# A change to a kernel

A Trainium2 kernel in raw Bass for eight cores. Each change is traced through the code before it is run; then its result is given, and at the end why.

## The inputs

From the reference program:

~~~python
kernel_name = 'mk_decoder_preln_d1_seqx_r8_33bf95'
~~~

The reference program's inputs, by name, type and shape, before any split over the cores:

~~~text
x: float32 [16, 56, 256]
ctx_2048: float32 [16, 1500, 256]
L0_attn_W_Q: float32 [16, 256, 128]
L0_attn_W_K: float32 [16, 256, 128]
L0_attn_W_V: float32 [16, 256, 128]
L0_attn_W_O: float32 [16, 128, 256]
L0_attn_b_Q: float32 [16, 128]
L0_attn_b_K: float32 [16, 128]
L0_attn_b_V: float32 [16, 128]
L0_attn_b_O: float32 [256]
L0_xattn_ln_w: float32 [256]
L0_xattn_ln_b: float32 [256]
L0_xattn_wq: float32 [2048, 256]
L0_xattn_wq_scale: float32 []
L0_xattn_q_in_scale: float32 [256]
L0_xattn_wqx: float32 [2048, 256]
L0_xattn_wqx_scale: float32 []
L0_xattn_qx_in_scale: float32 [256]
L0_xattn_wk: float32 [1024, 256]
L0_xattn_wk_scale: float32 []
L0_xattn_k_in_scale: float32 [256]
L0_xattn_wv: float32 [1024, 256]
L0_xattn_wv_scale: float32 []
L0_xattn_v_in_scale: float32 [256]
L0_xattn_w_kv_x: float32 [2048, 256]
L0_xattn_qln_w: float32 [128]
L0_xattn_qln_b: float32 [128]
L0_xattn_kln_w: float32 [128]
L0_xattn_kln_b: float32 [128]
L0_xattn_qxln_w: float32 [128]
L0_xattn_qxln_b: float32 [128]
L0_xattn_kxln_w: float32 [128]
L0_xattn_kxln_b: float32 [128]
L0_xattn_wproj: float32 [256, 4096]
L0_xattn_proj_w_scale: float32 []
L0_xattn_proj_in_scale: float32 []
L0_xattn_proj_smooth: float32 [4096]
L0_ffn_norm_w: float32 [256]
L0_ffn_gate_w: float32 [16, 256]
L0_ffn_gate_b: float32 [16]
L0_ffn_w1: float32 [16, 512, 256]
L0_ffn_b1: float32 [16, 512]
L0_ffn_w2: float32 [16, 256, 256]
L0_ffn_b2: float32 [16, 256]
~~~

## The kernel

This version passes the check below. Parts that the changes do not touch are left out, as marked.

~~~python
from collections import namedtuple
from contextlib import ExitStack
import numpy as np
import concourse.bass as bass
from concourse import mybir
F32 = mybir.dt.float32
F32R = mybir.dt.float32r
BF16 = mybir.dt.bfloat16
U16 = mybir.dt.uint16
ALU = mybir.AluOpType
ACT = mybir.ActivationFunctionType
AX_X = mybir.AxisListType.X
AX_XY = mybir.AxisListType.XY
NCORES = 8
B_ALL, S, C = 16, 56, 256
B = B_ALL // NCORES
SC = 1500
NH, G, D = 16, 8, 128
HPG = NH // G
KC = C // 128
# ... lines 21 to 24 left out
TT_C, NT_C = 125, 12
E, I, TOPK = 16, 256, 4
# ... lines 27 to 33 left out
V_QLW, V_QLB, V_KLW, V_KLB, V_QXLW, V_QXLB, V_KXLW, V_KXLB = 14, 15, 16, 17, 18, 19, 20, 21
# ... lines 35 to 42 left out
NA, NX = len(ATTN_CHUNKS), len(X_CHUNKS)
# ... lines 44 to 47 left out
KT_D = 2 * TT_C
ND = SC // KT_D
NLOAD = B * ND
UNITS_N = 4
NU = NLOAD * UNITS_N
NROW = G * NT_C
QN = HPG * S
QR = 128
NM = NH * S // QR
NCHUNK = B * NM
NW = 4
R1, R1_RAW, EARLY = 8, 10, 2
NSLOT, PC = 4, 3
def wait(eng, sem, n):
    if n > 0:
        eng.wait_ge(sem, n)
class Chain:
    def __init__(self, sem):
        self.eng, self.sem, self.n = None, sem, 0
    def on(self, eng):
        self.eng = eng
# ... lines 69 to 73 left out
def quantise(dve, link, out, y, work, m):
# ... lines 75 to 83 left out
    for done in k.w1_lo_done:
        wait(sp, done, e - R1_RAW + 1)
    sp.dma_start(k.w1_raw[e % R1_RAW], k.d_w1[e]).then_inc(k.w1_loaded[e % R1_RAW], 16)
def w1_upper(act, k, e):
    act.wait_ge(k.w1_loaded[e % R1_RAW], 16 * (e // R1_RAW + 1))
    act.activation(k.w1_hi[e % len(k.w1_hi)], k.w1_raw[e % R1_RAW], ACT.Copy).then_inc(k.w1_hi_done, 1)
def w1_lower(eng, k, e, kc):
    eng.wait_ge(k.w1_hi_done, e + 1)
    hi, lo = k.w1_hi[e % len(k.w1_hi)], k.w1_lo[e % len(k.w1_lo)]
    eng.tensor_tensor(lo[:, kc, :], k.w1_raw[e % R1_RAW][:, kc, :], hi[:, kc, :].bitcast(F32),
                      ALU.subtract).then_inc(k.w1_lo_done[kc], 1)
class KeyUnits:
# ... lines 96 to 98 left out
    def at(u):
        n, part = divmod(u, UNITS_N)
# ... lines 101 to 104 left out
    def split(self, n):
        at = slice(n % ND * KT_D, (n % ND + 1) * KT_D)
# ... lines 107 to 113 left out
    def split_hi(self, act, n):
        k = self.k
        act.wait_ge(k.cT_loaded[n % 3], 16 * (n // 3 + 1))
        act.activation(self.split(n)[0], self.stage(n), ACT.Copy).then_inc(k.cT_hi_done, 1)
    def square(self, act, u):
# ... lines 119 to 121 left out
        act.activation(k.sq[u % 4], k.p_keys[u % 2][0:TT_C], ACT.Square, scale=float(D) ** -0.5).then_inc(k.k_squared, 1)
    def split_lo(self, pool, n):
        k = self.k
        hi, lo = self.split(n)
        pool.wait_ge(k.cT_hi_done, n + 1)
        pool.tensor_tensor(lo, self.stage(n), hi.bitcast(F32), ALU.subtract).then_inc(k.cT_lo_done, 1)
# ... lines 128 to 142 left out
    def project(self, pe, u):
        k = self.k
        n, b, t0, half, tile = self.at(u)
        pe.wait_ge(k.cT_lo_done, n + 1)
        if u < UNITS_N:
            pe.wait_ge(k.wk_lo_done, half + 1)
        wait(pe, k.k_squared, u - 1)
        hi, lo = k.cT_hi[b], k.cT_lo[b]
        terms = [(x, w, kc) for kc in range(KC) for x, w in ((hi, k.wk_hi), (hi, k.wk_lo), (lo, k.wk_hi))]
        for i, (x, w, kc) in enumerate(terms):
            ins = pe.matmul(k.p_keys[u % 2][0:TT_C].rearrange("p g e -> p (g e)"), x[:, kc, t0:t0 + TT_C],
                            w[:, kc, half * CH:(half + 1) * CH], start=i == 0, stop=i == len(terms) - 1)
        ins.then_inc(k.k_projected, 1)
    def turn_rows(self, pe, b):
        k = self.k
        pe.wait_ge(k.wk_turn_read, HC)
        pe.wait_ge(k.k_powed, ND * (b + 1))
        pe.transpose(k.p_aux[0:NROW, 0:TT_C], k.krs[:, b, :], k.ident[0:TT_C, 0:TT_C]).then_inc(k.rows_turned, 1)
    def read_rows(self, act, b):
        k = self.k
        act.wait_ge(k.rows_turned, b + 1)
        act.activation(k.rows[:, b, :], k.p_aux[0:NROW, 0:TT_C], ACT.Copy).then_inc(k.rows_read, 1)
    def store_rows(self, sp, b):
        k = self.k
        sp.wait_ge(k.rows_read, b + 1)
        sp.dma_start(k.d_rows[b * G:(b + 1) * G, :].rearrange("g (t p) -> (g t) p", p=TT_C), k.rows[:, b, :]).then_inc(k.rows_stored[b], 16)
    def load_deviations(self, sp, i):
# ... lines 170 to 174 left out
        while row < QR:
            g, at = divmod(QR * m + row, QN)
            n = min(QN - at, QR - row)
            sp.dma_start(k.inv_dev(i)[row:row + n, :], k.d_rows[b * G + g:b * G + g + 1, :].to_broadcast([n, SC])).then_inc(k.dev_loaded[i % 2], 16)
# ... lines 179 to 184 left out
def row_deviation(dve, link, k, ve, var, scale=None):
# ... lines 186 to 208 left out
def in_order(steps):
    return [(name, n) for time, name, n in sorted(steps, key=lambda step: step[0])]
# ... lines 211 to 214 left out
A_UNIT_PARTS = ((16, 1.2, 12.0), (12, 12.0, 22.0))
A_POWER_LAG = 1.0
A_CONTEXT, A_SCALES = {"key_centre": (-2.0, 1.3), "key_hi": (-1.5, 1.4), "key_lo": (-1.4, 1.45)}, 6.4
# ... lines 218 to 222 left out
def spread(*parts):
    return [first + (last - first) * i / count for count, first, last in parts for i in range(count)]
def unit_steps(first, times, lags, power_lag):
    steps = []
    for u, at in enumerate(times, first):
# ... lines 228 to 231 left out
def attention_order():
    steps = [(-3, "turn_x", 0), (A_SCALES, "scales", 0)] + [(time, name, n) for name, times in A_CONTEXT.items() for n, time in enumerate(times)]
    times = spread(*A_UNIT_PARTS)
# ... lines 235 to 244 left out
def attention_phase(nc, k):
    order = attention_order()
    keys = KeyUnits(k)
    with ExitStack() as ctx:
# ... lines 249 to 277 left out
        scored, masked, maxed, signed = sig("scored"), sig("masked"), sig("maxed"), sig("signed")
        exped, inverted, weighed = sig("exped"), sig("inverted"), sig("weighed")
        mixed, mixed_read, summed, added = sig("mixed"), sig("mixed_read"), sig("summed"), k.attended
# ... lines 281 to 287 left out
        def sync(sp):
# ... lines 289 to 303 left out
            sp.dma_start(bo[:], k.d_bo.to_broadcast([T2, C])).then_inc(loaded, 16)
# ... lines 305 to 312 left out
        def scalar(act):
            act.wait_ge(sel_done, 1)
            act.activation(sel, sel_rows[:].unsqueeze(2).to_broadcast([T2, NA, T2]), ACT.Copy).then_inc(sel_ready, 1)
            for step, n in order:
                if step == "turn_x":
                    act.wait_ge(x_turned, 1)
                    act.activation(xT[:], k.tp[:, 0:KC, :], ACT.Copy).then_inc(x_copied, 1)
                if step == "key_hi":
                    act.wait_ge(wk_centred, n + 1)
                    act.activation(wk_half(k.wk_hi, n), wk_half(wk_raw, n), ACT.Copy).then_inc(wk_hi_done, 1)
                if step == "ctx_hi":
                    keys.split_hi(act, n)
                if step == "copy":
# ... lines 326 to 328 left out
                    act.activation(biased[i % 2], k.pj[n % 2], ACT.Copy).then_inc(biased_done, 1)
                if step == "values":
                    act.wait_ge(k.projected, n + 1)
                    wait(act, mixed, n // 3 - 1)
                    act.activation(k.v[n // 3 % 2][:].rearrange("p h e -> p (h e)"), k.pj[n % 2], ACT.Copy).then_inc(v_done, 1)
                if step == "turn_read":
                    j, r = divmod(n, 3)
                    act.wait_ge(turned, turn_use["turn", n] + 1)
                    wait(act, scored, j - 1)
                    act.activation((k.qT, k.kTs)[r][j % 2][:], k.tp, ACT.Copy).then_inc(turned_read, 1)
# ... lines 339 to 347 left out
                if step == "turn_w_read":
                    act.wait_ge(turned, turn_use["turn_w", n] + 1)
                    wait(act, mixed, n)
                    act.activation(k.aT[:], k.tp[0:T2], ACT.Copy).then_inc(turned_read, 1)
                if step == "mix_read":
                    act.wait_ge(mixed, n + 1)
                    wait(act, summed, n)
                    act.activation(zT[:], k.pz, ACT.Copy).then_inc(mixed_read, 1)
                if step == "k_square":
                    keys.square(act, n)
                if step == "keys_turn_read":
# ... lines 359 to 361 left out
                    act.activation(k.wkT[:, 2 * n:2 * n + 2], k.p_aux.rearrange("p (g k c) -> p g k c", g=2, k=KC), ACT.Copy,
                                   scale=k.vec[:, V_KXLW:V_KXLW + 1]).then_inc(wk_turn_read, 1)
# ... lines 364 to 395 left out
        def vector(dve):
# ... lines 397 to 402 left out
            dve.tensor_tensor(b_r[LO_ROW:], b_raw[LO_ROW:], b_r[LO_ROW:].bitcast(F32), ALU.subtract).then_inc(b_ready, 1)
            for step, n in order:
                if step == "key_centre":
# ... lines 406 to 409 left out
                    dve.tensor_tensor(heads, heads, w_mean[:].unsqueeze(3).to_broadcast([128, KC, HC, D]),
                                      ALU.subtract).then_inc(wk_centred, 1)
                if step == "key_lo":
                    dve.wait_ge(wk_hi_done, n + 1)
                    dve.tensor_tensor(wk_half(k.wk_lo, n), wk_half(wk_raw, n), wk_half(k.wk_hi, n).bitcast(F32),
                                      ALU.subtract).then_inc(k.wk_lo_done, 1)
# ... lines 416 to 438 left out
                if step == "mask":
                    s = n % 2
                    dve.wait_ge(scored, n + 1)
# ... lines 442 to 462 left out
        def tensor(pe):
            for step, n in order:
# ... lines 465 to 493 left out
                if step == "score":
                    pe.wait_ge(turned_read, turn_use["turn", 3 * n + 1] + 1)
# ... lines 496 to 498 left out
                    ins.then_inc(scored, 1)
# ... lines 500 to 505 left out
                if step == "mix":
# ... lines 507 to 511 left out
                    ins.then_inc(mixed, 1)
# ... lines 513 to 531 left out
X_HEAD_LAGS = {"score": 2.4, "greatest": 2.9, "exp": 3.1, "sum": 3.1, "weigh": 3.2, "turn_w": 3.8, "turn_w_read": 3.9, "mix": 4.4, "smooth": 5.0, "quantise": 5.9}
X_QUERY_LAGS = {"stats": 0.1, "power": 0.9, "apply": 1.6, "turn": 2.2, "turn_read": 2.3}
X_SPLIT_LAGS = {"query": 3.3, "query_hi": 3.8, "query_lo": 4.0}
# ... lines 535 to 537 left out
X_PART_LAGS = {"ctx_hi": -1.9, "ctx_lo": -1.8}
X_PARTS, X_PART_LOADS = 11, {4: (11,)}
X_TURN = -7.6
X_ROWS_AT = (-NX, 5 * NX)
X_ROWS = {"rows_turn": 1.4, "rows_read": 1.7}
def cross_order():
    steps = [(-NX, "norm_x", 0), (X_TURN, "turn_x", 0)]
    sources = []
    for c, (kind, j) in enumerate(X_CHUNKS):
        if kind not in sources:
            sources += [kind]
            steps += [(c + lag, name, len(sources) - 1) for name, lag in X_SOURCE_LAGS.items()]
        steps += [(c, "project", c)]
        steps += [(c + X_VALUES, "values", c)] if kind == "v" else [(c + lag, name, c) for name, lag in (X_QUERY_LAGS if kind == "x" else X_CHUNK_LAGS).items()]
# ... lines 552 to 558 stand in the diff
    steps += unit_steps(first, times, X_UNIT_LAGS, X_POWER_LAG)
    for n in range(first // UNITS_N, NLOAD):
        steps += [(times[UNITS_N * n - first] + lag, name, n) for name, lag in X_PART_LAGS.items()]
    steps += [(at + lag, name, b) for b, at in enumerate(X_ROWS_AT) for name, lag in X_ROWS.items()]
    return in_order(steps)
def cross_phase(nc, k):
    order = cross_order()
    keys = KeyUnits(k)
    with ExitStack() as ctx:
# ... lines 568 to 573 left out
        xn = sb("xn", [T2, C])
# ... lines 575 to 590 left out
        scored, biased, exped, smoothed = sig("scored"), sig("biased"), sig("exped"), sig("smoothed")
        inverted, weighed, mixed = sig("inverted"), sig("weighed"), sig("mixed")
# ... lines 593 to 615 left out
        def scalar(act):
            for step, n in order:
# ... lines 618 to 635 left out
                if step == "values":
                    half = X_CHUNKS[n][1]
                    act.wait_ge(projected, NA + n + 1)
                    act.activation(k.v[half][:].rearrange("p h e -> p (h e)"), k.pj[n % 2], ACT.Copy).then_inc(v_done, 1)
                if step == "apply":
                    i = norm_n[n]
                    act.wait_ge(shifted_mean, i + 1)
                    if i >= 2:
                        old = [c for c in norm_n if norm_n[c] == i - 2][0]
                        act.wait_ge(turned, turn_use["turn", old] + 1)
                    for h in range(HC):
                        ins = act.activation(k.tok[i % 2][:, h * D:(h + 1) * D], k.pj[n % 2][:, h * D:(h + 1) * D], ACT.Identity,
                                             scale=hrs[:, i % 2, h:h + 1], bias=hsh[:, i % 2, h:h + 1])
                    ins.then_inc(tok_done, 1)
                if step == "turn_read":
                    kind, j = X_CHUNKS[n]
                    ln = X_LN[kind]
                    act.wait_ge(turned, turn_use["turn", n] + 1)
                    src = k.tp
                    if kind == "q":
                        wait(act, scored, j - 1)
# ... lines 657 to 664 left out
                if step == "query_hi":
                    act.wait_ge(q_made, n + 1)
                    act.activation(k.q_hi[:, :, :, n * QN:(n + 1) * QN], q_at(n), ACT.Copy).then_inc(q_hi_done, 1)
# ... lines 668 to 679 left out
                if step == "turn_w_read":
                    act.wait_ge(turned, turn_use["turn_w", n] + 1)
                    wait(act, mixed, n)
                    act.activation(k.aT[:], k.tp[0:T2], ACT.Copy).then_inc(turned_read, 1)
                if step == "smooth":
                    act.wait_ge(mixed, n + 1)
# ... lines 686 to 711 left out
        def vector(dve):
            link = k.in_turn.on(dve)
            for step, n in order:
# ... lines 715 to 717 left out
                if step == "source_q":
                    dve.wait_ge(xy_done, n + 1)
                    quantise(dve, link, xq[:, X_SOURCE[sources[n]]], xy[:, n], xw[:], xm[:]).then_inc(xq_rounded, 1)
# ... lines 721 to 733 left out
                if step == "query_lo":
                    dve.wait_ge(q_hi_done, n + 1)
                    dve.tensor_tensor(k.q_lo[:, :, :, n * QN:(n + 1) * QN], q_at(n), k.q_hi[:, :, :, n * QN:(n + 1) * QN].bitcast(F32),
                                      ALU.subtract).then_inc(k.q_lo_done, 1)
# ... lines 738 to 740 left out
                if step == "greatest":
                    s = n % 2
                    dve.wait_ge(scored, n + 1)
# ... lines 744 to 750 left out
                if step == "quantise":
# ... lines 752 to 754 left out
                    quantise(dve, link, k.core[:, hs, :], y[n % 2][:], yw[:], ym[:]).then_inc(quantised, 1)
                if step == "k_sums":
                    keys.sums(dve, n)
        def tensor(pe):
            for step, n in order:
# ... lines 760 to 787 left out
                if step == "query":
                    before = order[:order.index((step, n))]
                    wait(pe, k.q_lo_done, n - 1)
                    wait(pe, k.rows_read, sum(s == "rows_turn" for s, _ in before))
# ... lines 792 to 796 left out
                    if n % 2 == 0:
                        pe.wait_ge(turned_read, turn_use["turn", chunk_of["x", n // 2]] + 1)
                        for b in range(B):
                            for m in range(NM):
                                if n // 2 * 2 * QN < QR * (m + 1) <= (n // 2 + 1) * 2 * QN:
                                    at = b * NM + m
# ... lines 803 to 810 left out
                if step == "rows_turn":
                    before = order[:order.index((step, n))]
                    wait(pe, k.q_lo_done, sum(s == "query" for s, _ in before))
                    keys.turn_rows(pe, n)
                if step == "score":
                    pe.wait_ge(turned_read, turn_use["turn", chunk_of["q", n]] + 1)
# ... lines 817 to 822 left out
                    ins.then_inc(scored, 1)
# ... lines 824 to 829 left out
                if step == "mix":
# ... lines 831 to 833 left out
                    for h in range(HC):
                        ins = pe.matmul(k.pz[:, h, :], k.v[n // 2][:, HC // HPG * (n % 2) + h // HPG, :], k.aT[:, h, :],
                                        start=True, stop=True)
                    ins.then_inc(mixed, 1)
                if step == "k_project":
                    keys.project(pe, n)
        return Phase(sync, scalar, gpsimd, vector, tensor)
GROUPS = ((0, 1), (2, 3), (4, 5, 6), (7, 8, 9), (10, 11), (12, 13))
SLOT_OF = (0, 1, 2, 3, 0, 1, 2, 3, 1, 2, 0, 1, 2, 3)
GROUP_OF = {i: n for n, group in enumerate(GROUPS) for i in group}
# ... lines 844 to 861 stand in the diff
            return ctx.enter_context(nc.sbuf_tensor(f"c_{name}", shape, dt))
        def sig(name):
            return k.sig(f"c_{name}")
        k.early_at = -(-nc.sbuf_base // 32) * 32
        c_hi, c_lo = sb("c_hi", [TT_C, NT_C, C], F32R), sb("c_lo", [TT_C, NT_C, C], F32R)
        P = [sb(f"P{j}", [QR, SC]) for j in range(2)]
        wv = sb("wv", [128, KC, G * D])
        UT = sb("UT", [128, KC, NM * QR])
        k.early_end = nc.sbuf_base
        mx, ebias = sb("mx", [QR, 2]), sb("ebias", [QR, 2])
        esum, rsum = sb("esum", [QR, 4]), sb("rsum", [QR, 4])
        y, ym, yw = (sb(name, [128, HC * QN], BF16) for name in ("y", "ym", "yw"))
        stage = k.stageT + [sb(f"stage{j}", [128, CH]) for j in range(ND - 3)]
        again = [buffer[:, 0:KC * KT_D].rearrange("p (k t) -> p k t", k=KC) for buffer in stage]
        p_w = [buffer[:].rearrange("p (h c) -> p h c", h=CW) for buffer in stage]
        def chunks_in(buffers):
            parts = []
            for buffer in buffers:
                flat = buffer[:].rearrange("p k n -> p (k n)")
                parts += [flat[:, n * CW * C:(n + 1) * CW * C].rearrange("p (h c) -> p h c", h=CW) for n in range(flat.shape[1] // (CW * C))]
            return parts
        split_at = [chunks_in((k.cT_main[0], k.wk_hi)), chunks_in((k.cT_main[1], k.wk_lo))]
        NPS = len(split_at[0])
        osc = sb("osc", [T2, 1])
        turn_banks = [k.banks[0:TT_C, j, :].rearrange("p (a q) -> p a q", a=4) for j in (6, 7)]
        mix_banks = [k.banks[:, j, :] for j in (0, 1)]
        p_out = k.banks[:, 2, :]
        p_proj = k.banks[0:T2, 3, 0:C]
        wv_loaded, c_hi_done, c_lo_done = sig("wv_loaded"), sig("c_hi_done"), sig("c_lo_done")
        c_loaded = k.c_loaded
        scored, weighted, biased, exped, summed = k.scored, sig("weighted"), sig("biased"), sig("exped"), sig("summed")
        scaled, p_turned, PT_hi_done, PT_lo_done, mixed = sig("scaled"), sig("p_turned"), sig("PT_hi_done"), sig("PT_lo_done"), k.mixed
        UT_done, out_done, smoothed, quantised = sig("UT_done"), k.out_done, sig("smoothed"), sig("quantised")
        stage_loaded, again_hi_done = [sig(f"stage_loaded{j}") for j in range(ND)], sig("again_hi_done")
        again_lo_done = [sig("again_lo_done_pool"), sig("again_lo_done_dve")]
        p_hi_done, p_lo_done = sig("p_hi_done"), [sig("p_lo_done_pool"), sig("p_lo_done_dve")]
        p_used, projected, added = sig("p_used"), sig("projected"), sig("added")
        k.projected_out = added
        def scores(i):
            first = 0 if i in (1, 3) else 3
            return k.banks[:, first:first + 3, 0:SC // 3]
        def p_hi(c):
# ... lines 904 to 911 stand in the diff
        def slots(n):
            places = [SLOT_OF[i] for i in GROUPS[n]]
            return slice(min(places), max(places) + 1)
        def turned_at(i, r):
            return turn_banks[(3 * i + r) % 2]
        def mixed_at(n, kc):
            return mix_banks[kc][:, 0:len(GROUPS[n]) * QR]
        def out_at(n):
            return p_out[:, 0:len(GROUP_HEADS[n]) * QN]
        def heads_of(n):
            first = HPG * GROUP_HEADS[n][0]
            return slice(first, first + HPG * len(GROUP_HEADS[n])), GROUPS[n][0] // NM
        def again_lo(eng, j):
# ... lines 925 to 930 stand in the diff
                sp.dma_start(k.stageC[p % 2], k.d_ctx[p // NPC, :, PC * (p % NPC):PC * (p % NPC + 1), :]).then_inc(c_loaded[p % 2], 16)
            def load_again(j):
                sp.dma_start(again[j], k.d_ctxT[1, :, :, j * KT_D:(j + 1) * KT_D].rearrange("k p t -> p k t")).then_inc(stage_loaded[j], 16)
            def load_deviations(i):
                wait(sp, weighted, i - 1 if i >= 4 else 0)
                keys.load_deviations(sp, i)
            sp.wait_ge(k.q_lo_done, G)
# ... lines 938 to 944 left out
            for j in range(ND):
# ... lines 946 to 957 left out
            for i in range(12, NCHUNK):
                load_deviations(i)
            for c in range(NP):
                if c < NPW:
                    sp.wait_ge(again_lo_done[c % 2], c // 2 + 1)
                if c >= NPW:
                    done, n = p_lo_done[c % 2], (c - NPW) // 2 + 1
                    sp.wait_ge(done, n)
                sp.dma_start(p_w[c % NPW], k.d_proj_w[:, CW * c:CW * (c + 1), :]).then_inc(stage_loaded[c % NPW], 16)
            sp.wait_ge(c_lo_done, B * NPC)
            for e in range(EARLY):
                load_w1(sp, k, e)
# ... lines 970 to 993 stand in the diff
                act.activation(k.PT_hi[0:TT_C, SLOT_OF[i], 4 * r:4 * r + 4, :], turned_at(i, r), ACT.Copy).then_inc(PT_hi_done, 1)
            def mixture(n):
                act.wait_ge(mixed, MIX_STEPS * (n + 1))
                order = sorted(GROUPS[n], key=lambda i: SLOT_OF[i])
                for kc in range(KC):
                    at = 0
                    while at < len(order):
                        run = 1
                        while at + run < len(order) and order[at + run] == order[at] + run:
                            run += 1
                        first = order[at] % NM
                        ins = act.activation(UT[:, kc, first * QR:(first + run) * QR], mixed_at(n, kc)[:, at * QR:(at + run) * QR], ACT.Copy)
                        at += run
                ins.then_inc(UT_done, 1)
            def projection_hi(c):
                act.wait_ge(stage_loaded[c % NPW], 16 * (c // NPW + 2))
                if c == 0:
                    act.wait_ge(scored, 3 * NCHUNK)
# ... lines 1012 to 1065 stand in the diff
            link = k.in_turn.on(dve)
            dve.wait_ge(k.q_lo_done, G)
# ... lines 1068 to 1075 stand in the diff
                wait(dve, p_turned, 3 * (i - 1))
                dve.tensor_tensor_reduce(P[i % 2][:].rearrange("p (a t) -> p a t", a=3), scores(i),
                                         k.inv_dev(i).rearrange("p (a t) -> p a t", a=3), 1.0, NEG, ALU.mult, ALU.max,
                                         mx[:, one]).then_inc(weighted, 1)
                dve.wait_ge(weighted, i + 1)
                link(dve.tensor_scalar(mx[:, one], mx[:, one], offset, None, ALU.add))
# ... lines 1082 to 1094 stand in the diff
                                  ALU.subtract).then_inc(PT_lo_done, 1)
            def quantised_output(n):
                hs, b = heads_of(n)
                count = hs.stop - hs.start
                size = count * S
                dve.wait_ge(out_done, n + 1)
                wait(dve, quantised, n)
                rsm = k.rsm[:, NH + hs.start:NH + hs.stop].unsqueeze(2).to_broadcast([128, count, S])
                dve.tensor_tensor(y[:, 0:size].rearrange("p (h s) -> p h s", h=count), out_at(n).rearrange("p (h s) -> p h s", h=count),
                                  rsm, ALU.mult).then_inc(smoothed, 1)
                dve.wait_ge(smoothed, n + 1)
# ... lines 1106 to 1155 stand in the diff
                    j = 4 * r + a
                    ins = pe.transpose(turned_at(i, r)[:, a, :], P[i % 2][:, j * TT_C:(j + 1) * TT_C], k.ident[:])
                ins.then_inc(p_turned, 1)
            def mix(n, step):
                pe.wait_ge(PT_lo_done, 3 * GROUPS[n][-1] + (MIX_STEP * (step + 1) - 1) // 4 + 1)
                if step == 0:
                    wait(pe, UT_done, n)
                    if n == 0:
                        pe.wait_ge(weighted, 4)
                if GROUPS[n][0] % NM == 0:
                    pe.wait_ge(c_lo_done, NPC * (GROUPS[n][0] // NM) + step + 1)
                for j in range(MIX_STEP * step, MIX_STEP * (step + 1)):
                    for kc in range(KC):
                        for t, (c, p) in enumerate(((c_hi, k.PT_hi), (c_hi, k.PT_lo), (c_lo, k.PT_hi))):
                            ins = pe.matmul(mixed_at(n, kc), c[:, j, kc * 128:(kc + 1) * 128], p[0:TT_C, slots(n), j, :],
                                            start=j == 0 and t == 0, stop=j == NT_C - 1 and t == 2)
                ins.then_inc(mixed, 1)
            def project_out(n):
                pe.wait_ge(UT_done, n + 1)
                wait(pe, smoothed, n)
                if n == 0:
                    pe.wait_ge(wv_loaded, 16)
                for i, g in enumerate(GROUP_HEADS[n]):
                    for kc in range(KC):
                        ins = pe.matmul(out_at(n)[:, i * QN:(i + 1) * QN], wv[:, kc, g * D:(g + 1) * D], UT[:, kc, g * QN:(g + 1) * QN],
                                        start=kc == 0, stop=kc == KC - 1)
                ins.then_inc(out_done, 1)
            def project(c):
                pe.wait_ge(p_lo_done[c % 2], c // 2 + 1)
                if c == 0:
                    pe.wait_ge(weighted, NCHUNK)
                if c >= NP // 2:
                    last = HPG * c - NH + HPG - 1
                    pe.wait_ge(quantised, [n + 1 for n in range(len(GROUPS)) if GROUPS[n][0] >= SECOND and last < heads_of(n)[0].stop][0])
                for t in range(CW):
                    n = CW * c + t
                    x = k.core[:, n, :] if n < NH else k.xout[:, n - NH, :]
                    pe.matmul(p_proj, x, p_hi(c)[:, t, :], start=n == 0, stop=False)
                    ins = pe.matmul(p_proj, x, p_lo(c)[:, t, :], start=False, stop=n == 2 * NH - 1)
                ins.then_inc(p_used if c < NP - 1 else projected, 1)
            pe.wait_ge(k.q_lo_done, G)
            pe.wait_ge(k.quantised, NQUAD)
# ... lines 1198 to 1225 stand in the diff
    BEST = 8
    AHEAD = NPH - 2
    with ExitStack() as ctx:
        def sb(name, shape, dt=F32):
            return ctx.enter_context(nc.sbuf_tensor(f"d_{name}", shape, dt))
        at = [k.early_at]
        def early(name, shape, dt=F32):
            size = int(np.prod(shape[1:])) * 4
            at[0] += size
            assert at[0] <= k.early_end
            return nc.alloc_sbuf_tensor_at(f"d_{name}", shape, dt, offset=at[0] - size)
# ... lines 1237 to 1241 left out
        w2 = [early(f"w2_{j}", [128, NI, C]) for j in range(R2)]
# ... lines 1243 to 1259 left out
        p_gate, py = k.banks[:, 6, :], k.banks[0:T2, 7, :]
# ... lines 1261 to 1263 left out
        w2_loaded += [(sem, 16 * (NQUAD // 2)) for sem in k.wo_loaded] + [(sem, 16 * (B * NT_C // PC // 2)) for sem in k.c_loaded] + [(sig("w2_loaded"), 0)]
# ... lines 1265 to 1273 left out
        mixed, finished = sig("mixed"), sig("finished")
        def sync(sp):
            def load_w2(e):
                wait(sp, mixed, e - R2 + 1)
                sp.dma_start(w2[e % R2][:], k.d_w2[e]).then_inc(w2_loaded[e % R2][0], 16)
            sp.wait_ge(k.mixed, MIX_STEPS * len(GROUPS))
            load_w1(sp, k, EARLY)
            load_w1(sp, k, EARLY + 1)
            sp.wait_ge(k.out_done, len(GROUPS))
# ... lines 1283 to 1298 left out
        def scalar(act):
# ... lines 1300 to 1303 left out
            act.activation(sel[:], sel_rows[:].unsqueeze(2).to_broadcast([128, E, T2]), ACT.Copy).then_inc(sel_ready, 1)
            act.wait_ge(b_loaded, 64)
            act.activation(b_r[:], b_raw[:], ACT.Copy).then_inc(b_copied, 1)
# ... lines 1307 to 1316 left out
            for s in range(E + 1):
                if s + 2 + AHEAD < E:
                    upper(s + 2 + AHEAD)
                if s < E:
                    act.wait_ge(clipped, s + 1)
                    wait(act, acted, s - 1)
                    act.activation(sg[s % 2][:], a[s % 2][:], ACT.Sigmoid, scale=1.702).then_inc(sigmoided, 1)
                if s >= 1:
                    e = s - 1
                    act.wait_ge(act_turned, e + 1)
                    wait(act, mixed, e - 1)
                    act.activation(aT[e % 2][:], turned_at[e % 2], ACT.Copy).then_inc(act_copied, 1)
        def gpsimd(pool):
            pool.wait_ge(k.out_done, len(GROUPS))
# ... lines 1331 to 1338 left out
            pool.tensor_tensor(b_r[LO_ROW:], b_raw[LO_ROW:], b_r[LO_ROW:].bitcast(F32), ALU.subtract).then_inc(b_ready, 1)
# ... lines 1340 to 1342 left out
        def vector(dve):
# ... lines 1344 to 1350 left out
            dve.tensor_tensor(x_lo[:], xT[:], x_hi[:].bitcast(F32), ALU.subtract).then_inc(x_ready, 1)
# ... lines 1352 to 1387 left out
            dve.wait_ge(mixed, E)
            dve.tensor_tensor(k.x[:], py[:, 0:C], k.x[:], ALU.add).then_inc(finished, 1)
        def tensor(pe):
# ... lines 1391 to 1394 left out
            def hidden_layer(e):
                for done in k.w1_lo_done:
                    pe.wait_ge(done, e + 1)
                wait(pe, hid_read, e - NPH + 1)
                terms = [(x, w, kc) for x, w in ((x_hi, k.w1_hi), (x_hi, k.w1_lo), (x_lo, k.w1_hi)) for kc in range(KC)]
# ... lines 1400 to 1407 left out
            def turn(e):
# ... lines 1409 to 1413 left out
            def output_layer(e):
# ... lines 1415 to 1418 left out
                ins.then_inc(mixed, 1)
# ... lines 1420 to 1443 left out
def decoder_layer(nc, d, out):
# ... lines 1445 to 1452 left out
    with ExitStack() as whole:
# ... lines 1454 to 1467 left out
        k.mixed, k.out_done = sig("context_mixed"), sig("context_out_done")
        k.dev_loaded = [sig(f"dev_loaded{j}") for j in range(2)]
        k.scored = sig("context_scored")
# ... lines 1471 to 1473 left out
        k.wo_loaded, k.c_loaded = ([sig(f"{name}_loaded{j}") for j in range(2)] for name in ("wo", "c"))
# ... lines 1475 to 1492 left out
        k.wk_hi, k.wk_lo = (placed(name, [128, KC, G * D], F32R) for name in ("wk_hi", "wk_lo"))
        in_wk = [over(f"inv_dev{j}", under, [128, SC]) for j, under in enumerate(("wk_hi", "wk_lo"))]
        k.q_hi, k.q_lo = (sb(whole, name, [128, KC, B, NH * S], F32R) for name in ("q_hi", "q_lo"))
        k.PT_hi, k.PT_lo = (placed(name, [128, NSLOT, NT_C, QR], F32R) for name in ("PT_hi", "PT_lo"))
# ... lines 1497 to 1503 left out
        k.stageC = [buffer[0:TT_C].rearrange("p j g e -> p (j g e)")[:, 0:PC * C].rearrange("p (t c) -> p t c", t=PC) for buffer in sq]
        k.w1_raw = [buffer[:].rearrange("p j g e -> p (j g e)").rearrange("p (k n) -> p k n", k=KC) for buffer in sq]
        def experts_in(buffer, axes):
            flat, size = buffer[:].rearrange(axes), KC * 2 * I
# ... lines 1508 to 1579 left out
def kernel(**inputs):
# ... lines 1581 to 1583 left out
    at = {n[len("L0_attn_"):]: a for n, a in f.items() if n.startswith("L0_attn_")}
# ... lines 1585 to 1628 left out
~~~

## The check

Each version is built for the chip and then run in the instruction-level simulator with its race detector on. The run must end, and the outputs must be finite and agree with the reference within bounds. A version can fail by a data race, a semaphore race, a deadlock, NaN or inf, wrong values, a read of memory that it has not written, or a refusal by the build. The simulator fills memory that was never written with NaN and refuses most reads of bytes that still belong to an earlier tile.

## Change 1, to the kernel above

~~~diff
--- before.py
+++ after.py
@@ -552,7 +552,7 @@
         steps += [(c + lag, name, j) for name, lag in X_HEAD_LAGS.items()] if kind == "q" else []
         if kind == "x":
             for i in range(2):
-                steps += [(c + i + lag, name, 2 * j + i) for name, lag in X_SPLIT_LAGS.items()]
+                steps += [(c + i / 2 + lag, name, 2 * j + i) for name, lag in X_SPLIT_LAGS.items()]
     steps += [(4 * NX, "offset_read", 0)]
     times = spread(*X_UNIT_PARTS)
     first = NU - len(times)
@@ -844,18 +844,35 @@
 GROUP_HEADS = ((0, 1), (2, 3), (4, 5, 6, 7), (0, 1, 2), (3, 4), (5, 6, 7))
 MIX_STEP = 3
 MIX_STEPS = NT_C // MIX_STEP
-MIX_ROUNDS = {3: (0, 0, 2), 4: (0, 2, 4), 5: (1, 0, 2), 6: (1, 2, 4), 7: (2, 0, 2), 8: (2, 2, 4), 10: (3, 0, 2), 11: (3, 2, 4), 12: (4, 0, 2), 13: (4, 2, 4), 14: (5, 0, 2), 15: (5, 2, 4)}
-OUT_ROUNDS = {5: 0, 7: 1, 9: 2, 12: 3, 14: 4, 16: 5}
-ROUNDS, START = 17, 3
+SECOND = NM
+CW = HPG
+NP = 2 * NH // CW
+NPC = NT_C // PC
+C_SCORE, C_TURN, C_HI, C_LO = (0.0, 0.1, 0.3), (1.05, 1.15, 1.2), (1.06, 1.16, 1.21), (1.07, 1.17, 1.22)
+C_CHUNK_LAGS, C_SCALE = {"soft": 0.5, "exp": 0.6, "sum": 0.65}, (0.7, 0.75, 0.8)
+C_LATE = (0.3, 0.2, 0.1)
+C_MIX, C_MIX_PACE = (2.4, 2.4, 1.4, 1.4, 1.4, 1.4), 0.5
+C_GROUP_LAGS = {"mixture": 1.9, "out": 2.1, "quantise": 2.3}
+C_CONTEXT, C_CONTEXT_LAGS = (-0.3, 0.3, 0.8, 1.3, 8.35, 8.85, 9.35, 9.85), {"ctx_hi": 0.0, "ctx_lo": 0.05}
+C_AGAIN, C_AGAIN_LAGS = (6.1, 6.2, 6.3, 6.4, 6.5, 6.6), {"again_hi": 0.0, "again_lo": 0.05}
+C_SPLIT, C_SPLIT_LAGS = ((4, 13.85, 14.0), (10, 14.3, 15.5), (2, 16.0, 16.2)), {"p_hi": 0.0, "p_lo": 0.05}
+C_PROJECT = ((5, 16.0, 16.4), (11, 16.6, 17.5))
+def context_order():
+    steps = []
+    for i in range(NCHUNK):
+        at = i + (C_LATE[i] if i < len(C_LATE) else 0.0)
+        steps += [(i + lag, "score", (i, t)) for t, lag in enumerate(C_SCORE)]
+        steps += [(at + lag, name, i) for name, lag in C_CHUNK_LAGS.items()]
+        steps += [(at + lag, name, (i, r)) for name, lags in (("scale", C_SCALE), ("turn", C_TURN), ("hi", C_HI), ("lo", C_LO)) for r, lag in enumerate(lags)]
+    for n, group in enumerate(GROUPS):
+        steps += [(group[-1] + C_MIX[n] + C_MIX_PACE * step, "mix", (n, step)) for step in range(MIX_STEPS)]
+        steps += [(group[-1] + C_MIX[n] + lag, name, n) for name, lag in C_GROUP_LAGS.items()]
+    for times, lags in ((C_CONTEXT, C_CONTEXT_LAGS), (C_AGAIN, C_AGAIN_LAGS), (spread(*C_SPLIT), C_SPLIT_LAGS), (spread(*C_PROJECT), {"project": 0.0})):
+        steps += [(time + lag, name, n) for name, lag in lags.items() for n, time in enumerate(times)]
+    return in_order(steps)
 def context_phase(nc, k):
-    NPC = NT_C // PC
-    SECOND = NM
-    CT_ROUND = SECOND - 1
-    C_ROUNDS = {0: (0, 1), 1: (2, 3), 8: (4, 5), 9: (6, 7)}
-    CW, NPW = HPG, ND
-    NP = 2 * NH // CW
-    SPLIT_ROUNDS = {13: (0, 1, 2, 3), 14: (4, 5, 6, 7, 8, 9, 10, 11, 12, 13), 15: (14, 15)}
-    PROJ_ROUNDS = {15: (0, 1, 2, 3, 4), 16: (5, 6, 7, 8, 9, 10, 11, 12, 13, 14, 15)}
+    order = context_order()
+    NPW = ND
     keys = KeyUnits(k)
     with ExitStack() as ctx:
         def sb(name, shape, dt=F32):
@@ -904,8 +921,6 @@
             return split_at[0][c % NPS]
         def p_lo(c):
             return split_at[1][c % NPS]
-        def there(i):
-            return 0 <= i < NCHUNK
         def slot_free(i):
             old = [n for n in range(i) if SLOT_OF[n] == SLOT_OF[i]]
             return MIX_STEPS * (GROUP_OF[old[-1]] + 1) if old else 0
@@ -925,6 +940,9 @@
             at = slice(j * KT_D, (j + 1) * KT_D)
             eng.wait_ge(again_hi_done, j + 1)
             eng.tensor_tensor(k.cT_main[1][:, :, at], again[j], k.cT_main[0][:, :, at].bitcast(F32), ALU.subtract).then_inc(again_lo_done[j % 2], 1)
+        def projection_lo(eng, c):
+            eng.wait_ge(p_hi_done, c + 1)
+            eng.tensor_tensor(p_lo(c), p_w[c % NPW], p_hi(c).bitcast(F32), ALU.subtract).then_inc(p_lo_done[c % 2], 1)
         def sync(sp):
             def load_C(p):
                 wait(sp, c_lo_done, p - 1)
@@ -970,24 +988,18 @@
         def scalar(act):
             def again_hi(j):
                 act.wait_ge(stage_loaded[j], 16)
-                act.wait_ge(scored, 3 * CT_ROUND + j // 2 + 1)
+                act.wait_ge(scored, 3 * (SECOND - 1) + j // 2 + 1)
                 act.activation(k.cT_main[0][:, :, j * KT_D:(j + 1) * KT_D], again[j], ACT.Copy).then_inc(again_hi_done, 1)
             def exp(i):
-                if not there(i):
-                    return
                 act.wait_ge(biased, i + 1)
                 act.activation(P[i % 2][:], P[i % 2][:], ACT.Exp, scale=SCALE, bias=ebias[:, i % 2:i % 2 + 1],
                                accum_out=esum[:, i % 4:i % 4 + 1]).then_inc(exped, 1)
             def scale(i, part):
-                if not there(i):
-                    return
                 if part == 0:
                     act.wait_ge(summed, i + 1)
                 at = P[i % 2][:, part * (SC // 3):(part + 1) * (SC // 3)]
                 act.mul(at, at, rsum[:, i % 4:i % 4 + 1]).then_inc(scaled, 1)
             def weights_hi(i, r):
-                if not there(i):
-                    return
                 act.wait_ge(p_turned, 3 * i + r + 1)
                 if r == 0:
                     wait(act, mixed, slot_free(i))
@@ -1012,54 +1024,45 @@
                     act.wait_ge(weighted, NCHUNK)
                 wait(act, p_used, c - NPS + 1)
                 act.activation(p_hi(c), p_w[c % NPW], ACT.Copy).then_inc(p_hi_done, 1)
+            def split_C(p):
+                act.wait_ge(c_loaded[p % 2], 16 * (p // 2 + 1))
+                if p >= NPC:
+                    act.wait_ge(mixed, MIX_STEPS * GROUP_OF[SECOND - 1] + p % NPC + 1)
+                at = PC * (p % NPC)
+                act.activation(c_hi[:, at:at + PC, :], k.stageC[p % 2], ACT.Copy).then_inc(c_hi_done, 1)
             act.wait_ge(k.q_lo_done, G)
             act.wait_ge(k.quantised, NQUAD)
-            for s in range(ROUNDS):
-                if s <= START:
-                    exp(s)
-                    weights_hi(s - 2, 2)
-                    weights_hi(s - 1, 0)
-                    weights_hi(s - 1, 1)
-                    if s == START:
-                        weights_hi(s - 1, 2)
-                else:
-                    for r in range(3):
-                        if s == CT_ROUND:
-                            again_hi(2 * r)
-                            again_hi(2 * r + 1)
-                        weights_hi(s - 1, r)
-                    exp(s)
-                for part in range(3):
-                    scale(s, part)
-                if s in MIX_ROUNDS and MIX_ROUNDS[s][2] == MIX_STEPS and s < ROUNDS - 2:
-                    mixture(MIX_ROUNDS[s][0])
-                if s == ROUNDS - 2:
-                    mixture(MIX_ROUNDS[s][0])
-                for c in SPLIT_ROUNDS.get(s, ()):
-                    projection_hi(c)
+            for step, n in order:
+                if step == "exp":
+                    exp(n)
+                if step == "scale":
+                    scale(*n)
+                if step == "hi":
+                    weights_hi(*n)
+                if step == "mixture":
+                    mixture(n)
+                if step == "ctx_hi":
+                    split_C(n)
+                if step == "again_hi":
+                    again_hi(n)
+                if step == "p_hi":
+                    projection_hi(n)
             for e in range(EARLY):
                 w1_upper(act, k, e)
         def gpsimd(pool):
             def split_C(p):
                 at = slice(PC * (p % NPC), PC * (p % NPC + 1))
-                pool.wait_ge(c_loaded[p % 2], 16 * (p // 2 + 1))
-                if p >= NPC:
-                    pool.wait_ge(mixed, MIX_STEPS * GROUP_OF[SECOND - 1] + p % NPC + 1)
-                pool.tensor_copy(c_hi[:, at, :], k.stageC[p % 2]).then_inc(c_hi_done, 1)
                 pool.wait_ge(c_hi_done, p + 1)
                 pool.tensor_tensor(c_lo[:, at, :], k.stageC[p % 2], c_hi[:, at, :].bitcast(F32), ALU.subtract).then_inc(c_lo_done, 1)
             pool.wait_ge(k.q_lo_done, G)
             pool.wait_ge(k.quantised, NQUAD)
-            for s in range(ROUNDS):
-                if s == CT_ROUND:
-                    for j in range(0, ND, 2):
-                        again_lo(pool, j)
-                for p in C_ROUNDS.get(s, ()):
-                    split_C(p)
-                for c in SPLIT_ROUNDS.get(s, ()):
-                    if c % 2 == 0:
-                        pool.wait_ge(p_hi_done, c + 1)
-                        pool.tensor_tensor(p_lo(c), p_w[c % NPW], p_hi(c).bitcast(F32), ALU.subtract).then_inc(p_lo_done[0], 1)
+            for step, n in order:
+                if step == "ctx_lo":
+                    split_C(n)
+                if step == "again_lo" and n % 2 == 0:
+                    again_lo(pool, n)
+                if step == "p_lo" and n % 2 == 0:
+                    projection_lo(pool, n)
             for e in range(EARLY):
                 w1_lower(pool, k, e, 0)
         def vector(dve):
@@ -1068,8 +1071,6 @@
             dve.wait_ge(k.quantised, NQUAD)
             link(dve.tensor_tensor(osc[:], k.vec[0:T2, V_SPI:V_SPI + 1], k.vec[0:T2, V_SPW:V_SPW + 1], ALU.mult))
             def softmax_bias(i):
-                if not there(i):
-                    return
                 one, offset = slice(i % 2, i % 2 + 1), k.qb[:, i:i + 1]
                 dve.wait_ge(scored, 3 * (i + 1))
                 dve.wait_ge(k.dev_loaded[i % 2], 32 * (i // 2 + 1))
@@ -1082,13 +1083,9 @@
                 wait(dve, exped, i - 1)
                 dve.tensor_scalar(ebias[:, one], offset, mx[:, one], SCALE, ALU.subtract, ALU.mult).then_inc(biased, 1)
             def weight_sum(i):
-                if not there(i):
-                    return
                 dve.wait_ge(exped, i + 1)
                 dve.reciprocal(rsum[:, i % 4:i % 4 + 1], esum[:, i % 4:i % 4 + 1]).then_inc(summed, 1)
             def weights_lo(i, r):
-                if not there(i):
-                    return
                 at = (SLOT_OF[i], slice(4 * r, 4 * r + 4))
                 dve.wait_ge(PT_hi_done, 3 * i + r + 1)
                 dve.tensor_tensor(k.PT_lo[0:TT_C, at[0], at[1], :], turned_at(i, r), k.PT_hi[0:TT_C, at[0], at[1], :].bitcast(F32),
@@ -1106,50 +1103,37 @@
                 at, mw, ww = (t[:, 0:size].rearrange("p (h s) -> p h s", h=count) for t in (y, ym, yw))
                 quantise(dve, link, k.xout[:, hs, b * S:(b + 1) * S], at, ww, mw).then_inc(quantised, 1)
                 dve.wait_ge(quantised, n + 1)
-            for s in range(ROUNDS):
-                if s <= START:
-                    softmax_bias(s)
-                    weights_lo(s - 2, 2)
-                    weights_lo(s - 1, 0)
-                    weights_lo(s - 1, 1)
-                    if s == START:
-                        weights_lo(s - 1, 2)
-                else:
-                    for r in range(3):
-                        if s == CT_ROUND:
-                            again_lo(dve, 2 * r + 1)
-                        weights_lo(s - 1, r)
-                    softmax_bias(s)
-                weight_sum(s)
-                if s in OUT_ROUNDS:
-                    quantised_output(OUT_ROUNDS[s])
-                for c in SPLIT_ROUNDS.get(s, ()):
-                    if c % 2 == 1:
-                        dve.wait_ge(p_hi_done, c + 1)
-                        dve.tensor_tensor(p_lo(c), p_w[c % NPW], p_hi(c).bitcast(F32), ALU.subtract).then_inc(p_lo_done[1], 1)
+            for step, n in order:
+                if step == "soft":
+                    softmax_bias(n)
+                if step == "sum":
+                    weight_sum(n)
+                if step == "lo":
+                    weights_lo(*n)
+                if step == "quantise":
+                    quantised_output(n)
+                if step == "again_lo" and n % 2 == 1:
+                    again_lo(dve, n)
+                if step == "p_lo" and n % 2 == 1:
+                    projection_lo(dve, n)
             dve.wait_ge(projected, 1)
             dve.scalar_tensor_tensor(k.x[:], p_proj, osc[:], k.x[:], ALU.mult, ALU.add).then_inc(added, 1)
             dve.wait_ge(added, 1)
         def tensor(pe):
-            def score(i, *parts):
-                if not there(i):
-                    return
+            def score(i, t):
                 b, m = divmod(i, NM)
-                for t in parts:
-                    if t == 0:
-                        wait(pe, weighted, i - 1 if i in (1, 2, 3) else i)
-                    if i >= SECOND:
-                        for done in again_lo_done:
-                            pe.wait_ge(done, t + 1)
-                    at = slice(t * (SC // 3), (t + 1) * (SC // 3))
-                    hi, lo = (c[:, :, at] for c in k.cT_main)
-                    terms = [(x, c, kc) for kc in range(KC) for x, c in ((k.q_hi, hi), (k.q_hi, lo), (k.q_lo, hi))]
-                    for n, (x, c, kc) in enumerate(terms):
-                        ins = pe.matmul(scores(i)[:, t, :], x[:, kc, b, m * QR:(m + 1) * QR], c[:, kc, :], start=n == 0, stop=n == len(terms) - 1)
-                    ins.then_inc(scored, 1)
+                if t == 0:
+                    wait(pe, weighted, i - 1 if i in (1, 2, 3) else i)
+                if i >= SECOND:
+                    for done in again_lo_done:
+                        pe.wait_ge(done, t + 1)
+                at = slice(t * (SC // 3), (t + 1) * (SC // 3))
+                hi, lo = (c[:, :, at] for c in k.cT_main)
+                terms = [(x, c, kc) for kc in range(KC) for x, c in ((k.q_hi, hi), (k.q_hi, lo), (k.q_lo, hi))]
+                for n, (x, c, kc) in enumerate(terms):
+                    ins = pe.matmul(scores(i)[:, t, :], x[:, kc, b, m * QR:(m + 1) * QR], c[:, kc, :], start=n == 0, stop=n == len(terms) - 1)
+                ins.then_inc(scored, 1)
             def turn_weights(i, r):
-                if not there(i):
-                    return
                 pe.wait_ge(scaled, 3 * i + r + 1)
                 wait(pe, PT_lo_done, 3 * i + r - 1)
                 for a in range(4):
@@ -1198,28 +1182,17 @@
             pe.wait_ge(k.k_squared, NU)
             pe.wait_ge(k.rows_read, B)
             pe.wait_ge(k.qb_done, 1)
-            for s in range(ROUNDS):
-                n, first, last = MIX_ROUNDS.get(s, (0, 0, 0))
-                if s <= START:
-                    score(s, 0, 1, 2)
-                    turn_weights(s - 2, 2)
-                    turn_weights(s - 1, 0)
-                    turn_weights(s - 1, 1)
-                else:
-                    score(s, 0)
-                    turn_weights(s - 1, 0)
-                    score(s, 1)
-                    turn_weights(s - 1, 1)
-                    turn_weights(s - 1, 2)
-                    score(s, 2)
-                if s == START:
-                    turn_weights(s - 1, 2)
-                if s in OUT_ROUNDS:
-                    project_out(OUT_ROUNDS[s])
-                for step in range(first, last):
-                    mix(n, step)
-                for c in PROJ_ROUNDS.get(s, ()):
-                    project(c)
+            for step, n in order:
+                if step == "score":
+                    score(*n)
+                if step == "turn":
+                    turn_weights(*n)
+                if step == "mix":
+                    mix(*n)
+                if step == "out":
+                    project_out(n)
+                if step == "project":
+                    project(n)
         return Phase(sync, scalar, gpsimd, vector, tensor)
 def expert_phase(nc, k):
     R2, NPH = 12, 4
~~~

### Trace

1. Hunks in order.
   - X_SPLIT: `c + i + lag` becomes `c + i / 2 + lag`, moving the odd query, query_hi and query_lo half a round earlier.
   - Constants: the round tables go. `SECOND, CW, NP, NPC` become module names, and `context_order()` gives one timed list.
   - `there` is removed. `projection_lo` is added (p_hi_done, p_lo_done).
   - scalar: `split_C` is added (c_loaded, mixed, c_hi_done, c_hi, stageC), and the loop is driven by order.
   - gpsimd: the c_hi copy and its two waits are removed.
   - vector and tensor: loops are driven by order, and `score` takes one t.

2. Constants. NM = 16*56/128 = 7, B = 2, NCHUNK = 14, ND = 6 = NPW, KC = 2, CW = 2, NP = 16, NPC = 4, MIX_STEPS = 4. `in_order` sorts on time only, so tuple values of n are never compared. `mixture` has its own local `order`, which does not disturb the scalar loop reading the outer one.

3. Cross hunk. For j, query 2j is at c+3.3 and query 2j+1 at c+3.8, with hi at +0.5 and lo at +0.7 after each. Each engine keeps query numbers rising, and `wait(pe, k.q_lo_done, n - 1)` still refers to an earlier query: the lo of n-2 comes a whole round before. The `rows_turn` wait counts from the order, so it adapts. X_CHUNKS and lines 792 to 796 are left out, so the remainder cannot be closed from print.

4. c_hi now written by ACT. Reader: pool `wait_ge(c_hi_done, p + 1)`, then subtract, then c_lo_done. PE waits for c_lo_done NPC*b+step+1 before mix, which covers both halves. Does ACT overwrite c_hi under a reader? For p = 4 it waits for mixed 4*2+1 = 9, i.e. mix(2,0), the last reader of tiles 0..2; for p = 7 it waits for 12, i.e. mix(2,3). Pool's c_lo write follows c_hi_done, so it follows the same mixes. stageC reuse: `wait(sp, c_lo_done, p - 1)` covers ACT's read through c_hi_done. The first chunks, ctx_hi 0, 1 and 2 at -0.3, 0.3 and 0.8, stand before exp(0) at 0.9, so they need load_C(0..2) before SP waits on anything from exp. SP's order is in lines 938 to 957, left out; no guess is made.

5. Scores. score(1,0) waits for nothing and uses banks 0..2. score(2,0) waits for weighted 1, from soft(0) at 0.8. score(3,0) waits for 2, from soft(1) at 1.7. score(4,0) waits for 4, from soft(3) at 3.5. mix(0,0) at 3.4 waits for weighted 4: soft(3) needs scored 12, and score(3,2) is at 3.3 on PE, ahead of the mix. lo(2,r) needs turns at 3.15 to 3.3, also ahead. No cycle here.

6. Turn and slots. `turn` waits for PT_lo_done 3i+r-1, the use two before; lo(i,0) at +1.07 meets turn(i,2) at +1.2. Slot waits of hi:
   - i = 4 needs mixed 4; mix(0,3) is at 4.9 and hi at 5.06.
   - i = 6 needs 8; mix(1,3) is at 6.9 and hi at 7.06.
   - i = 8 needs 12; mix(2,3) is at 8.9 and hi at 9.06.
   - i = 11 needs 16; mix(3,3) is at 11.9 and hi at 12.06.
   
   All these release. P[i%2]: soft(i) waits for p_turned 3(i-1), and turn(i-2,2) is at most i-0.5, against i+0.5. Closed.

7. Second batch of context. again_hi(0..5) at 6.1 to 6.6 wait for scored 19, 19, 20, 20, 21, 21; score(6,2) is at 6.3. score(7,t) waits for t+1 on both again_lo_done semaphores, whose pieces end at 6.65. Each semaphore has one incrementing engine. Closed.

8. Mixture against mix. mix(n,0) waits for UT_done n. mixture times are 5.3, 7.3, 9.3, 12.3, 14.3, 16.3; the mix starts after the first are 5.4, 7.4, 10.4, 12.4, 14.4. Each mixture precedes the mix that needs it.

9. Tail on ACT. C_SPLIT gives p_hi 0..3 at 13.85 to 13.96, 4..13 at 14.3 + 0.12 each (13 at 15.38), 14 at 16.0 and 15 at 16.1. mixture(5) is at 13 + 1.4 + 1.9 = 16.3. So ACT's order ends with p_hi(13), p_hi(14), p_hi(15), mixture(5). The old code at s = 15 ran `mixture(MIX_ROUNDS[s][0])` first and then split 14 and 15.

10. Tail on PE. C_PROJECT gives project 0..4 at 16.0 to 16.32, then 5 at 16.6 onward. out(5) is at 13 + 1.4 + 2.1 = 16.5. PE's order is mix(5,3) at 15.9, project(0..4), out(5), project(5).

11. The slot wait `wait(act, p_used, c - NPS + 1)`. NPS is the number of 2*256 = 512-element chunks. cT_main[0] is sliced to 1500 columns by KC = 2, giving 3000//512 = 5; wk_hi is [128, 2, 1024], giving 2048//512 = 4. NPS = 9 (cT_main's declaration is left out, but its uses run over exactly 6 pieces of 250). p_hi(13) then needs p_used 5, which project(4) gives. p_hi(14) needs p_used 6, which only project(5) gives.

12. Is project(5) reachable? It sits behind out(5), whose `pe.wait_ge(UT_done, n + 1)` asks for 6. UT_done 6 comes only from mixture(5), which on ACT sits behind p_hi(14). ACT therefore waits for p_used 6 while PE holds at p_used 5 waiting for UT_done 6. Queues run in program order, so this is a cycle on every schedule. Would a wider cT_main avoid it? With NPS = 10, p_hi(15) at 16.1 needs p_used 6 and closes the same cycle; NPS = 11 would need 3584 elements in cT_main, far more than 3000.

13. The earlier p_hi(9..13) waits also look ahead on PE. p_hi(9) needs project(0) at 16.0. PE's mixes of group 5 before it need UT_done 5 (mixture(4) at 14.3, ahead of p_hi(9) at 14.9) and lo(13,r) at 14.07 to 14.22. They release, so execution reaches step 12's cycle.

14. Remaining: quantise(5) on DVE waits for out_done 6 and never proceeds. The DVE's p_lo(15) would follow p_hi(15), also stuck. No race or wrong read shows in the printed lines before that point. The forecast is a deadlock late in the context phase, between p_hi(14) on ACT and out(5) on PE.

Verdict before the run: it deadlocks (chance of passing: 5 in 100).

### Result

The version deadlocked.

~~~text
DeadlockException: Deadlock detected!
simulate(): machine quiescent with 14 timeline(s) still parked — deadlock:
  Core 0: PE waits for ACT, ACT waits for PE.
  Core 0: PE is stuck at I-4595 (EventSemaphore, just before kernel.py:1164): c_UT_done (Sem218) is 5 and must be >= 6. ACT I-1072 (Activation, kernel.py:1017) would add 1, but comes 4 instructions after I-1066, where ACT is stuck.
  Core 0: ACT is stuck at I-1066 (Activation, kernel.py:1026): c_p_used (Sem233) is 5 and must be >= 6. PE I-4606 (Matmult, kernel.py:1178) would add 1, but comes 1
~~~

## Trying a fix

Steps 9 to 12 already found this cycle: PE I-4595 is `out(5)` with c_UT_done (Sem218) at 5 of 6, and ACT I-1066 is `p_hi(14)` with c_p_used (Sem233) at 5 of 6. The message is cut. The `C_SPLIT` tail must follow `mixture(5)` at 16.3.

~~~diff
--- before.py
+++ after.py
@@ -856,5 +856,5 @@
 C_CONTEXT, C_CONTEXT_LAGS = (-0.3, 0.3, 0.8, 1.3, 8.35, 8.85, 9.35, 9.85), {"ctx_hi": 0.0, "ctx_lo": 0.05}
 C_AGAIN, C_AGAIN_LAGS = (6.1, 6.2, 6.3, 6.4, 6.5, 6.6), {"again_hi": 0.0, "again_lo": 0.05}
-C_SPLIT, C_SPLIT_LAGS = ((4, 13.85, 14.0), (10, 14.3, 15.5), (2, 16.0, 16.2)), {"p_hi": 0.0, "p_lo": 0.05}
+C_SPLIT, C_SPLIT_LAGS = ((4, 13.85, 14.0), (10, 14.3, 15.5), (2, 16.35, 16.55)), {"p_hi": 0.0, "p_lo": 0.05}
 C_PROJECT = ((5, 16.0, 16.4), (11, 16.6, 17.5))
 def context_order():
~~~

ACT now runs `mixture(5)` at 16.3, then `p_hi(14)` and `p_hi(15)` at 16.35 and 16.45. UT_done 6 frees `out(5)`, and `project(5)` and `project(6)` supply p_used 6 and 7. The p_lo steps at 16.4 and 16.5 still precede `quantise(5)` at 16.7, the old tail order. No count or buffer changes. The remaining risk is a fault in left-out lines or after the former stop, which seems small. Chance of passing: 91 in 100.

The patched version passed the check.

The pass confirms that placing `p_hi(14)` and `p_hi(15)` behind `mixture(5)` cures the cycle; the patched version was not run on a chip. It gives up only their place ahead of `mixture(5)` on ACT. `C_PROJECT` could be mended instead: with seven steps in its first part and nine in its second, `project(5)` and `project(6)` would precede `out(5)` (not run). The cross-phase hunk ran only together with the rest, so no run proves it alone.

## Why change 1 failed

The rule is in-order issue: the Trainium skill's PSUM page gives ACT a strict FIFO and MATMULs program order. Its hang page lists unsatisfiable semaphore waits as a cause, so a chip would hang too (not run).

Before the change, round 15 ran `mixture(MIX_ROUNDS[s][0])` ahead of splitting chunks 14 and 15, so a wait on ACT for `project(5)` never stood in front of what `out(5)` needed.

The trace in hindsight. The forecast was right, by the true cause. Steps 9 to 12 decided it, and the deadlock confirms the cycle. Step 11's count of places rests on a declaration that is left out. The message fits its 9: `p_hi(15)` and the two activations of `mixture(5)`, with one separate wait for the stage load, make up the 4 instructions behind `p_hi(14)`.

Step 14 is false in "quantise(5) on DVE waits for out_done 6": the DVE meets p_lo(15) at 16.15 before quantise(5) at 16.7, and parks there for p_hi_done 16.

Step 3's "comes a whole round before" rests on X_CHUNKS, left out; the gap is the chunk spacing minus 0.7. Step 4 leaves SP's order open. The failing run reached the last steps of the context phase and the patched version passed, so neither blocked it.

To carry over. When round-based loops become one timed order, list each engine's steps in sequence, the tail included, and check every wait, those for buffer reuse too, against what its supplier must pass first. Here one count of places, NPS, decided whether p_hi(14) needed a project step that stood behind out(5).
